# Reassignment of the PSUM banks that stage the turned convolution weights, with a reordering of GpSimd set-up work

A Trainium2 kernel in raw Bass, reviewed for correctness before it was run.

## The reference

~~~python
import numpy as np
import jax
import jax.numpy as jnp
def _softmax(x, axis=-1):
    return jax.nn.softmax(x, axis=axis)
def _gelu(x):
    return jax.nn.gelu(x, approximate=True)
def _silu(x):
    return jax.nn.silu(x)
def _sigmoid(x):
    return jax.nn.sigmoid(x)
def _layernorm(x, axis=-1, eps=1e-05):
    m = jnp.mean(x, axis=axis, keepdims=True)
    v = jnp.var(x, axis=axis, keepdims=True)
    return (x - m) / jnp.sqrt(v + eps)
def _scatter_add(tgt, idx, src, axis=0):
    return tgt.at[idx].add(src)
def _segment_sum(src, seg, n):
    return jax.ops.segment_sum(src, seg, n)
kernel_name = 'mk_adaln_ffn_d2_seqx_r8_d0916f'
def setup_inputs(seed: int=0):
    np.random.seed(seed)
    _w = jnp.asarray
    def _rec_inputs():
        import jax
        import jax.numpy as jnp
        _rk = jax.random.key(seed)
        x = -0.000125 + 0.9999 * jax.random.normal(jax.random.fold_in(_rk, 1), (32, 32, 512), jnp.float32)
        _lenS = 32 - jax.random.randint(jax.random.fold_in(_rk, 7), (32,), 0, max(1, 32 // 4) + 1, jnp.int32)
        _lenS2 = 32 - jax.random.randint(jax.random.fold_in(_rk, 8), (32,), 0, max(1, 32 // 4) + 1, jnp.int32)
        cond_128 = 0.0061147 + 1.02565 * jax.random.normal(jax.random.fold_in(_rk, 11), (32, 128), jnp.float32)
        fside_S_0 = -0.022604 + 0.987366 * jax.random.normal(jax.random.fold_in(_rk, 12), (32,), jnp.float32)
        return (x, cond_128, fside_S_0)
    x, cond_128, fside_S_0 = _rec_inputs()
    def _L0_cond_setup():
        import jax, jax.numpy as jnp
        import numpy as np
        from jax import lax
        N, C_IN, L = (32, 32, 512)
        C_OUT, K, GROUPS = (32, 9, 4)
        C_DIM, PAD, STRIDE = (128, 4, 1)
        key = jax.random.key(seed)
        k1, k2, k3, k4, k5 = jax.random.split(key, 5)
        x = jax.random.normal(k1, (N, C_IN, L), dtype=jnp.float32)
        c = jax.random.normal(k2, (N, C_DIM), dtype=jnp.float32)
        weight = jax.random.normal(k3, (C_OUT, C_IN // GROUPS, K), dtype=jnp.float32)
        c_weight = jax.random.normal(k4, (C_OUT, C_DIM), dtype=jnp.float32)
        bias = jax.random.normal(k5, (C_OUT,), dtype=jnp.float32)
        return {'x': x, 'c': c, 'weight': weight, 'c_weight': c_weight, 'bias': bias}
    _L0_cond_all = _L0_cond_setup()
    _L0_cond_in = {k: v for k, v in _L0_cond_all.items() if k in ('weight', 'c_weight')}
    del _L0_cond_all
    def _L0_ffn_setup():
        import jax, jax.numpy as jnp
        import numpy as np
        HID, INT, LAT, NE, K = (512, 1024, 256, 8, 2)
        LN_EPS = 1e-05
        def _layernorm(x, gamma, beta):
            mu = jnp.mean(x, axis=-1, keepdims=True)
            var = jnp.var(x, axis=-1, keepdims=True)
            return (x - mu) * jax.lax.rsqrt(var + LN_EPS) * gamma + beta
        key = jax.random.key(seed)
        ks = jax.random.split(key, 8)
        s = lambda d: 1.0 / np.sqrt(d)
        return {'hidden_states': jax.random.normal(ks[0], (4, 256, HID), jnp.float32), 'gate_w': jax.random.normal(ks[1], (HID, NE), jnp.float32) * s(HID), 'up_w': jax.random.normal(ks[2], (HID, INT), jnp.float32) * s(HID), 'down_w': jax.random.normal(ks[3], (INT, HID), jnp.float32) * s(INT), 'fc1_w': jax.random.normal(ks[4], (HID, LAT), jnp.float32) * s(HID), 'fc2_w': jax.random.normal(ks[5], (LAT, HID), jnp.float32) * s(LAT), 'expert_w': jax.random.normal(ks[6], (LAT, LAT), jnp.float32), 'ln_gamma': jnp.ones((HID,), jnp.float32), 'ln_beta': jnp.zeros((HID,), jnp.float32)}
    _L0_ffn_all = _L0_ffn_setup()
    _L0_ffn_in = {k: v for k, v in _L0_ffn_all.items() if k in ('gate_w', 'up_w', 'down_w', 'fc1_w', 'fc2_w', 'expert_w', 'ln_gamma', 'ln_beta')}
    del _L0_ffn_all
    def _L1_cond_setup():
        import jax, jax.numpy as jnp
        import numpy as np
        K = 8
        T = 1.0
        D_EMBD = 128
        IN_C = 32
        OUT_C = 32
        BS = 32
        H = 512
        HID = 128
        key = jax.random.key(seed)
        ks = jax.random.split(key, 10)
        s = lambda fan_in: 1.0 / np.sqrt(fan_in)
        return {'x': jax.random.normal(ks[0], (BS, IN_C, H), dtype=jnp.float32), 'embedding': jax.random.normal(ks[1], (BS, D_EMBD), dtype=jnp.float32), 'W0': jax.random.normal(ks[2], (D_EMBD, HID), dtype=jnp.float32) * s(D_EMBD), 'b0': jnp.zeros((HID,), dtype=jnp.float32), 'W1': jax.random.normal(ks[3], (HID, HID), dtype=jnp.float32) * s(HID), 'b1': jnp.zeros((HID,), dtype=jnp.float32), 'W2': jax.random.normal(ks[4], (HID, K), dtype=jnp.float32) * s(HID), 'b2': jnp.zeros((K,), dtype=jnp.float32), 'weight': jax.random.normal(ks[5], (K, OUT_C, IN_C, 1), dtype=jnp.float32) * s(IN_C), 'bias_k': jax.random.normal(ks[6], (K, OUT_C), dtype=jnp.float32) * 0.1}
    _L1_cond_all = _L1_cond_setup()
    _L1_cond_in = {k: v for k, v in _L1_cond_all.items() if k in ('W0', 'b0', 'W1', 'b1', 'W2', 'b2', 'weight', 'bias_k')}
    del _L1_cond_all
    def _L1_ffn_setup():
        import jax, jax.numpy as jnp
        import numpy as np
        import math
        E, DK, R = (8, 32, 16)
        SCALING = 16.0 / 16.0
        key = jax.random.key(seed)
        ks = jax.random.split(key, 7)
        Bt, S, Din, Dout = (4, 256, 512, 512)
        x = jax.random.normal(ks[0], (Bt, S, Din), jnp.float32)
        W = jax.random.normal(ks[1], (Dout, Din), jnp.float32) * 0.02
        b = jnp.zeros((Dout,), jnp.float32)
        Wq = jax.random.normal(ks[2], (E * DK, Din), jnp.float32) * 0.02
        Wk = jax.random.normal(ks[3], (E * DK, Din), jnp.float32) * 0.02
        A = jax.random.normal(ks[4], (E, R, Din), jnp.float32) * 0.02
        Bm = jax.random.normal(ks[5], (E, Dout, R), jnp.float32) * 0.02
        return {'x': x, 'W': W, 'b': b, 'Wq': Wq, 'Wk': Wk, 'A': A, 'Bm': Bm}
    _L1_ffn_all = _L1_ffn_setup()
    _L1_ffn_in = {k: v for k, v in _L1_ffn_all.items() if k in ('W', 'b', 'Wq', 'Wk', 'A', 'Bm')}
    del _L1_ffn_all
    return {'x': x, 'cond_128': cond_128, 'fside_S_0': fside_S_0, 'L0_cond_weight': _L0_cond_in['weight'], 'L0_cond_c_weight': _L0_cond_in['c_weight'], 'L0_ffn_gate_w': _L0_ffn_in['gate_w'], 'L0_ffn_up_w': _L0_ffn_in['up_w'], 'L0_ffn_down_w': _L0_ffn_in['down_w'], 'L0_ffn_fc1_w': _L0_ffn_in['fc1_w'], 'L0_ffn_fc2_w': _L0_ffn_in['fc2_w'], 'L0_ffn_expert_w': _L0_ffn_in['expert_w'], 'L0_ffn_ln_gamma': _L0_ffn_in['ln_gamma'], 'L0_ffn_ln_beta': _L0_ffn_in['ln_beta'], 'L1_cond_W0': _L1_cond_in['W0'], 'L1_cond_b0': _L1_cond_in['b0'], 'L1_cond_W1': _L1_cond_in['W1'], 'L1_cond_b1': _L1_cond_in['b1'], 'L1_cond_W2': _L1_cond_in['W2'], 'L1_cond_b2': _L1_cond_in['b2'], 'L1_cond_weight': _L1_cond_in['weight'], 'L1_cond_bias_k': _L1_cond_in['bias_k'], 'L1_ffn_W': _L1_ffn_in['W'], 'L1_ffn_b': _L1_ffn_in['b'], 'L1_ffn_Wq': _L1_ffn_in['Wq'], 'L1_ffn_Wk': _L1_ffn_in['Wk'], 'L1_ffn_A': _L1_ffn_in['A'], 'L1_ffn_Bm': _L1_ffn_in['Bm']}
def reference(x, cond_128, fside_S_0, L0_cond_weight, L0_cond_c_weight, L0_ffn_gate_w, L0_ffn_up_w, L0_ffn_down_w, L0_ffn_fc1_w, L0_ffn_fc2_w, L0_ffn_expert_w, L0_ffn_ln_gamma, L0_ffn_ln_beta, L1_cond_W0, L1_cond_b0, L1_cond_W1, L1_cond_b1, L1_cond_W2, L1_cond_b2, L1_cond_weight, L1_cond_bias_k, L1_ffn_W, L1_ffn_b, L1_ffn_Wq, L1_ffn_Wk, L1_ffn_A, L1_ffn_Bm):
    import jax
    import jax.numpy as jnp
    def _L0_cond_ref(x, c, weight, c_weight, bias):
        import jax, jax.numpy as jnp
        import numpy as np
        from jax import lax
        N, C_IN, L = (32, 32, 512)
        C_OUT, K, GROUPS = (32, 9, 4)
        C_DIM, PAD, STRIDE = (128, 4, 1)
        out = lax.conv_general_dilated(x, weight, window_strides=(STRIDE,), padding=[(PAD, PAD)], dimension_numbers=('NCH', 'OIH', 'NCH'), feature_group_count=GROUPS)
        ctx = jnp.einsum('nd,od->no', c, c_weight)
        out = out + ctx[:, :, None] + bias[None, :, None]
        return out
    def _L0_ffn_ref(hidden_states, gate_w, up_w, down_w, fc1_w, fc2_w, expert_w, ln_gamma, ln_beta):
        import jax, jax.numpy as jnp
        import numpy as np
        HID, INT, LAT, NE, K = (512, 1024, 256, 8, 2)
        LN_EPS = 1e-05
        def _layernorm(x, gamma, beta):
            mu = jnp.mean(x, axis=-1, keepdims=True)
            var = jnp.var(x, axis=-1, keepdims=True)
            return (x - mu) * jax.lax.rsqrt(var + LN_EPS) * gamma + beta
        logits = jnp.einsum('bsh,he->bse', hidden_states, gate_w)
        routing_weights, selected_experts = jax.lax.top_k(logits, K)
        h = jax.nn.relu(jnp.einsum('bsh,hi->bsi', hidden_states, up_w)) ** 2
        shared_out = jnp.einsum('bsi,ih->bsh', h, down_w)
        x_latent = jnp.einsum('bsh,hl->bsl', hidden_states, fc1_w)
        expert_out = jnp.einsum('bsl,lm->bsm', x_latent, expert_w)
        moe_out = expert_out * jnp.sum(routing_weights, axis=-1, keepdims=True)
        routed_out = jnp.einsum('bsl,lh->bsh', moe_out, fc2_w)
        return _layernorm(shared_out + routed_out, ln_gamma, ln_beta)
    def _L1_cond_ref(x, embedding, W0, b0, W1, b1, W2, b2, weight, bias_k):
        import jax, jax.numpy as jnp
        import numpy as np
        K = 8
        T = 1.0
        D_EMBD = 128
        IN_C = 32
        OUT_C = 32
        BS = 32
        H = 512
        HID = 128
        h = jax.nn.gelu(embedding @ W0 + b0, approximate=False)
        h = jax.nn.gelu(h @ W1 + b1, approximate=False)
        att = jax.nn.softmax((h @ W2 + b2) / T, axis=-1)
        agg_w = jnp.einsum('bk,koi->boi', att, weight[..., 0])
        agg_b = att @ bias_k
        out = jnp.einsum('boi,bih->boh', agg_w, x) + agg_b[:, :, None]
        return out
    def _L1_ffn_ref(x, W, b, Wq, Wk, A, Bm):
        import jax, jax.numpy as jnp
        import numpy as np
        import math
        E, DK, R = (8, 32, 16)
        SCALING = 16.0 / 16.0
        Bt, S, Din = x.shape
        result = jnp.einsum('bsi,oi->bso', x, W) + b
        q = jnp.einsum('bsi,ni->bsn', x, Wq).reshape(Bt, S, E, DK)
        k = jnp.einsum('bsi,ni->bsn', x, Wk).reshape(Bt, S, E, DK)
        scores = jnp.einsum('bsed,bsed->bse', q, k) / math.sqrt(DK)
        w = jax.nn.softmax(scores, axis=-1)
        h = jnp.einsum('bsi,eri->bser', x, A)
        combined = jnp.einsum('bse,bser,eor->bso', w, h, Bm) * SCALING
        return result + combined
    x = x + _L0_ffn_ref(_L0_cond_ref(x, cond_128, L0_cond_weight, L0_cond_c_weight, fside_S_0), L0_ffn_gate_w, L0_ffn_up_w, L0_ffn_down_w, L0_ffn_fc1_w, L0_ffn_fc2_w, L0_ffn_expert_w, L0_ffn_ln_gamma, L0_ffn_ln_beta)
    x = x + _L1_ffn_ref(_L1_cond_ref(x, cond_128, L1_cond_W0, L1_cond_b0, L1_cond_W1, L1_cond_b1, L1_cond_W2, L1_cond_b2, L1_cond_weight, L1_cond_bias_k), L1_ffn_W, L1_ffn_b, L1_ffn_Wq, L1_ffn_Wk, L1_ffn_A, L1_ffn_Bm)
    return x
_drawn_inputs = setup_inputs
def setup_inputs(seed=0):
    import zlib
    import numpy as np
    out = dict(_drawn_inputs(seed))
    spreads = {'L0_ffn_ln_gamma': (1.0, 0.2),
     'L0_ffn_ln_beta': (0.0, 0.1),
     'L1_cond_b0': (0.0, 0.8),
     'L1_cond_b1': (0.0, 0.8),
     'L1_cond_b2': (0.0, 0.623),
     'L1_ffn_b': (0.0, 0.1)}
    factors = {'L1_cond_bias_k': 5.069,
     'L1_ffn_Wq': 8.0,
     'L1_ffn_Wk': 8.0,
     'L1_ffn_A': 8.0,
     'L1_ffn_Bm': 8.0}
    for name, (base, spread) in spreads.items():
        noise = np.random.default_rng([zlib.crc32(name.encode()), seed]).standard_normal(out[name].shape)
        drawn = base * np.exp(spread * noise) if base else spread * noise
        out[name] = jnp.asarray(drawn.astype(out[name].dtype))
    for name, factor in factors.items():
        out[name] = (out[name] * factor).astype(out[name].dtype)
    return out
~~~

## The kernel before

This version failed with a data race:

~~~text
PsumBankConflict: PSUM bank conflict (core 0): Activation READ(PS) and the earlier PE WRITE(PS) both use PSUM bank 7, partitions 0-31, and nothing orders them: the earlier instruction is PE instruction #19 and engine Activation is only synchronized with PE instructions through #11. Two engines may not access one 2048-byte PSUM bank within the same 32-partition quadrant at the same time, reads included and whether or not their bytes overlap (here partitions 0-127 on PE and 0-127 on Activation): the bank is one single-ported RAM per partition and the hardware does not arbitrate. On trn2 the NEFF runs to completion and NRT reports TRAINIUM_NC_ERROR_TYPE_PSUM_COLLISION (NRT_EXEC_COMPLETED_WITH_ERR, code 1004), a colliding read can return corrupted data and a colliding Activation or DVE write is mostly dropped; measured for every pairing of a PE write, an Activation read or write and a DVE read or write in one block, clean across quadrants and across banks. Order the two with a semaphore wait, or put them on different banks. (neuron-cc's scheduler fences such pairs, in a pass concourse does not run; Tile serializes the accesses to each PSUM bank.)
Prior Instruction I-1214 :  PE Matmult out=[dt.float32@PS_set+3936:[[4096, 128], [1, 64]]] in=[dt.float32@ident_set:[[128, 64], [1, 64]], dt.float32@wc_pad_set+256:[[480, 64], [1, 128]]] start_tensor_calc=True stop_tensor_calc=True is_transpose=True tile_size=(64, 128) tile_position=(0, 0)  update:S[s_wcT]++1
[cut]
~~~

Parts that the change does not touch are left out, as marked.

~~~python
import math
from contextlib import ExitStack
import concourse.bass as bass
from concourse import mybir
F32 = mybir.dt.float32
F32R = mybir.dt.float32r
ALU = mybir.AluOpType
ACT = mybir.ActivationFunctionType
AX_X = mybir.AxisListType.X
P = 128
BANK = 512
def bass_adaln_ffn(
    nc: bass.Bass,
    x: bass.AP,
    cond_128: bass.AP,
    fside_S_0: bass.AP,
    L0_cond_weight: bass.AP,
    L0_cond_c_weight: bass.AP,
    L0_ffn_gate_w: bass.AP,
    L0_ffn_up_w: bass.AP,
    L0_ffn_down_w: bass.AP,
    L0_ffn_fc1_w: bass.AP,
# ... lines 23 to 41 left out
):
    N, C, L = x.shape
    CD = cond_128.shape[1]
    INT = L0_ffn_up_w.shape[1]
    LAT = L0_ffn_fc1_w.shape[1]
    NE = L0_ffn_gate_w.shape[1]
    KT = L0_cond_weight.shape[2]
    CG = L0_cond_weight.shape[1]
    KE, CHID = L1_cond_W2.shape[1], L1_cond_W0.shape[1]
    E, R, _ = L1_ffn_A.shape
    DK = L1_ffn_Wq.shape[0] // E
    EPS = 1e-5
    SPT = P // C
    TILES = N // SPT
    HALVES = 2
    TPH = TILES // HALVES
    NPH = N // HALVES
    TOKH = TPH * P
    PH = L // P
    IC = INT // P
    LC = LAT // P
    G = C // CG
    QW = E * DK
    HH = E * R // 2
    EH = E // 2
    QKW = QW + HH
    NWIN = 3
    XW = P + 2
    NR = 3
    SCALE = 1.0 / math.sqrt(DK)
    assert L == BANK and TOKH == BANK and PH == 4 and C == 32 and KT == 9 and 2 * QKW == 640
    xt_dram = x.rearrange("(t s) c l -> (s c) t l", s=SPT)
    out_dram = out.rearrange("(t s) c l -> (s c) t l", s=SPT)
    ctx_rows = nc.dram_tensor("ctx_rows", [N // 2, C], F32, kind="Internal").ap()
    mix_rows = nc.dram_tensor("mix_rows", [N, C], F32, kind="Internal").ap()
    sum_rows = nc.dram_tensor("sum_rows", [HALVES, P, TPH], F32, kind="Internal").ap()
    with ExitStack() as ctx:
        def sb(name, shape, dt=F32, scope=ctx):
            return scope.enter_context(nc.sbuf_tensor(name, shape, dt))
        def sem(name):
            return ctx.enter_context(nc.semaphore(name))
        PS = ctx.enter_context(nc.psum_tensor("PS", [P, 8, BANK], F32))
        D = [PS[:, b, :] for b in range(4)]
        U = [PS[:, 4, :], PS[:, 5, :]]
        M = [PS[:, 6, :], PS[:, 7, :]]
        QK = [(U[0], U[1]), (M[0], M[1])]
        ident = sb("ident", [P, P])
        ones_r = sb("ones_r", [P, P], F32R)
        ones = sb("ones", [P, P])
        X = sb("X", [P, TILES, L])
        XS = sb("XS", [P, NPH, XW])
        wconv = sb("wconv", [P, NWIN, P])
        up_hi = sb("up_hi", [P, IC, PH, P], F32R)
        up_lo = sb("up_lo", [P, IC, PH, P], F32R)
        dn_hi = sb("dn_hi", [P, IC, L], F32R)
        dn_lo = sb("dn_lo", [P, IC, L], F32R)
        fc_hi = sb("fc_hi", [P, PH, LAT], F32R)
        fc_lo = sb("fc_lo", [P, PH, LAT], F32R)
        ex_hi = sb("ex_hi", [P, LC, L], F32R)
        ex_lo = sb("ex_lo", [P, LC, L], F32R)
        gate_hl = sb("gate_hl", [P, PH, P], F32R)
        gate = sb("gate", [P, PH, NE])
        logit = sb("logit", [P, TPH, NE])
        gamma = sb("gamma", [P, L])
        rowb = sb("rowb", [P, L])
        B0 = sb("B0", [P, TOKH])
        B1 = sb("B1", [P, N * C])
        BD = sb("BD", [P, TILES, P])
        H_hi = sb("H_hi", [P, PH, TOKH], F32R)
        H_lo = sb("H_lo", [P, PH, TOKH], F32R)
        tf = sb("tf", [P, 2, PH, P])
        sbc = sb("sbc", [P, TOKH])
        top = sb("top", [P, TPH, 8])
        ssum = sb("ssum", [P, TPH])
        st6 = sb("st6", [P, 2, 6])
        mv = sb("mv", [P, TPH, 2])
        ve = sb("ve", [P, TPH])
        nhalf = sb("nhalf", [P, 1])
        rstd = sb("rstd", [P, TPH])
        sb("spare", [P, 40])
        qk_raw = sb("qk_raw", [P, PH, 2, QW])
        qs = sb("qs", [P, QW])
        pr = sb("pr", [P, QW])
        hw = sb("hw", [P, P])
        hwT_hi = sb("hwT_hi", [P, 2, P], F32R)
        hwT_lo = sb("hwT_lo", [P, 2, P], F32R)
        sm = sb("sm", [P, 2, 4, E])
        cT = sb("cT", [CD, 4, N])
        aggb = sb("aggb", [N, C])
        attT3 = sb("attT3", [96, N], F32R)
        attT2 = sb("attT2", [KE, 2 * N])[:, 0:N]
        turn2 = sb("turn2", [2 * N, N])
        bk = sb("bk", [KE, C])
# ... lines 135 to 153 left out
        with ExitStack() as raw:
            up_raw = sb("up_raw", [P, PH, INT], F32, raw)
            dn_raw = sb("dn_raw", [P, IC, L], F32, raw)
            fc_raw = sb("fc_raw", [P, PH, LAT], F32, raw)
            fc2 = sb("fc2", [P, LC, L], F32, raw)
        qkT_hi = sb("qkT_hi", [P, PH, 2, QKW], F32R)
        qkT_lo = sb("qkT_lo", [P, PH, 2, QKW], F32R)
# ... lines 161 to 165 left out
        tflat = tf[:].rearrange("p a b c -> p (a b c)")
        cond = fc2[:].rearrange("p c l -> p (c l)")
        glog = cond[0:2 * NE, 512:512 + TOKH]
        W0, W1, W2 = cond[:, 0:CHID], cond[:, CHID:2 * CHID], cond[:, 256:256 + KE]
# ... lines 170 to 179 left out
        b_raw = tflat[:, L:2 * L]
        fc2_hi, fc2_lo = dn_lo[:, 4:6, :], dn_lo[:, 6:8, :]
        exT_hi, exT_lo = (t.rearrange("p (c m) -> p c m", c=LC) for t in (ex_lo[:, 0, :], ex_lo[:, 1, :]))
        ld_c = sem("ld_c")
# ... lines 184 to 217 left out
        s_wcT = sem("s_wcT")
        s_wconv = sem("s_wconv")
        s_ctxw = sem("s_ctxw")
        s_B0 = sem("s_B0")
        s_exTp = sem("s_exTp")
        s_exTh = sem("s_exTh")
        s_exT = sem("s_exT")
        s_fc2h = sem("s_fc2h")
        s_fc2 = sem("s_fc2")
        s_E2p = sem("s_E2p")
        s_E2h = sem("s_E2h")
# ... lines 229 to 310 left out
        NG = 2 * PH + 2
# ... lines 312 to 350 left out
        XPARTS = [(0, 1), (1, 2), (2, TPH), (TPH, TILES)]
        XV = [10, 10, 10, 10]
# ... lines 353 to 357 left out
        def phase_copy(eng, s, j, t0, t1):
# ... lines 359 to 362 left out
            if eng is nc.vector:
                return nc.vector.tensor_copy(dst, src)
            return nc.scalar.activation(dst, src, ACT.Copy)
        @block.sync
        def _(sp):
# ... lines 368 to 375 left out
            sp.dma_start(fsb[:], fside_S_0.partition_broadcast(2 * N)).then_inc(ld_fs, 16)
            sp.dma_start(fc2[:], L0_ffn_fc2_w.rearrange("(c p) l -> p c l", p=P)).then_inc(ld_fc2, 16)
            sp.dma_start(gate[:], L0_ffn_gate_w.rearrange("(m p) e -> m p e", p=PH)).then_inc(ld_gate, 16)
            upv = L0_ffn_up_w.rearrange("(m p) i -> m p i", p=PH)
# ... lines 380 to 390 left out
            sp.dma_start(ctx_rows, rows[N // 2:N]).then_inc(s_ctxw, 16)
            sp.wait_ge(s_fc2, 1)
            for dst, src in ((W0, L1_cond_W0), (W1, L1_cond_W1), (W2, L1_cond_W2), (bk[:], L1_cond_bias_k)):
                sp.dma_start(dst, src).then_inc(ld_cond, 16)
# ... lines 395 to 414 left out
            load_blocks(a_raw, L1_ffn_A.rearrange("e r l -> (e r) l"), ld_ab)
            epb = C // R
            for a in range(PH):
                for e in range(epb):
                    bv = L1_ffn_Bm[a * epb + e].rearrange("(j c) r -> c j r", c=C)
                    sp.dma_start(b_raw[C * a:C * (a + 1)].rearrange("c (j e r) -> c j e r", e=epb, r=R)[:, :, e], bv)\
                        .then_inc(ld_ab, 16)
            sp.wait_ge(s_aggb, 1)
            sp.dma_start(mix_rows, aggb[:]).then_inc(s_mixw, 16)
            sp.wait_ge(s_mixw, 16)
            sp.dma_start(B1[:], mix_rows.rearrange("n o -> (n o)").partition_broadcast(P)).then_inc(s_B1, 16)
            sp.wait_ge(s_xb, TILES)
            sp.dma_start(rowb[:], L1_ffn_b.partition_broadcast(P)).then_inc(ld_b, 16)
            for T in range(TILES):
                sp.wait_ge(s_fin, T + 1)
                ls = slice(0, L if T < TILES - 1 else L // 2)
                sp.dma_start(out_dram[:, T, ls], X[:, T, ls]).then_inc(s_out, 16)
            sp.wait_ge(s_out, 16 * (TILES + 1))
        @block.gpsimd
        def _(pool):
            nc.gpsimd.memset(ident[:], 0.0).then_inc(s_ident, 1)
            nc.gpsimd.memset(wc_pad[:], 0.0).then_inc(s_zero, 1)
            pool.wait_ge(s_ident, 1)
            nc.gpsimd.affine_select(out=ident[:], in_=ident[:], compare_op=ALU.not_equal, fill=1.0, base=0,
                                    pattern=[[-1, P]], channel_multiplier=1).then_inc(s_ident, 1)
            nc.gpsimd.memset(gmask[:], 1.0).then_inc(s_gmask, 1)
            pool.wait_ge(s_gmask, 1)
            nc.gpsimd.affine_select(out=gmask[:], in_=gmask[:], compare_op=ALU.is_ge, fill=0.0, base=0,
                                    pattern=[[-CG, G]], channel_multiplier=1).then_inc(s_gmask, 1)
            pool.wait_ge(s_gmask, 2)
            nc.gpsimd.affine_select(out=gmask[:], in_=gmask[:], compare_op=ALU.is_ge, fill=0.0, base=CG - 1,
                                    pattern=[[CG, G]], channel_multiplier=-1).then_inc(s_gmask, 1)
            nc.gpsimd.memset(XS[:, :, 0:1], 0.0)
            nc.gpsimd.memset(XS[:, :, XW - 1:XW], 0.0).then_inc(s_zero, 1)
            nc.gpsimd.memset(turn2[:], 0.0).then_inc(s_turn2, 1)
            pool.wait_ge(s_turn2, 1)
            nc.gpsimd.affine_select(out=turn2[:], in_=turn2[:], compare_op=ALU.not_equal, fill=1.0, base=0,
                                    pattern=[[-1, N]], channel_multiplier=1).then_inc(s_turn2, 1)
            pool.wait_ge(s_turn2, 2)
            nc.gpsimd.affine_select(out=turn2[:], in_=turn2[:], compare_op=ALU.not_equal, fill=1.0, base=-N,
                                    pattern=[[-1, N]], channel_multiplier=1).then_inc(s_turn2, 1)
            nc.gpsimd.memset(nhalf[:], -0.5).then_inc(s_foldz, 1)
            pool.wait_ge(xs_v, 9)
            pool.wait_ge(s_foldz, 1)
            nc.gpsimd.memset(fold128[2 * N:P].bitcast(mybir.dt.uint32), 0).then_inc(s_foldz, 1)
            pool.wait_ge(s_foldz, 2)
            nc.gpsimd.memset(gate_hl[:].bitcast(mybir.dt.uint32), 0).then_inc(s_gatez, 1)
            nc.gpsimd.memset(tflat[0:96], 0.0).then_inc(s_wkz, 1)
            pool.wait_ge(s_fc2h, 1)
            nc.gpsimd.tensor_tensor(fc2_lo, fc2[:], fc2_hi.bitcast(F32), ALU.subtract).then_inc(s_fc2, 1)
            pool.wait_ge(s_fc2, 1)
            nc.gpsimd.memset(cond[0:N, 384:384 + 96], 0.0).then_inc(s_att3, 1)
            nc.gpsimd.memset(BD[:], 0.0).then_inc(s_zero, 1)
            pool.wait_ge(s_fch, 1)
            nc.gpsimd.tensor_tensor(fc_lo[:], fc_raw[:], fc_hi[:].bitcast(F32), ALU.subtract).then_inc(s_fc, 1)
            def split_dn(c):
                pool.wait_ge(s_dnh, c + 1)
                nc.gpsimd.tensor_tensor(dn_lo[:, c, :], dn_raw[:, c, :], dn_hi[:, c, :].bitcast(F32),
                                        ALU.subtract).then_inc(s_dn, 1)
            split_dn(0)
            def add_beta(T):
                if T == 0:
                    pool.wait_ge(ld_gb, 32)
                if T % TPH == 0:
                    pool.wait_ge(xs_v, 9 + T // TPH)
                    pool.wait_ge(xs_a, 6 + T // TPH)
                nc.gpsimd.tensor_tensor(X[:, T, :], X[:, T, :], rowb[:], ALU.add).then_inc(s_xb, 1)
            def norm_scale(T):
                t = T % TPH
                pool.wait_ge(s_mv, T + 1)
                if T >= TPH:
                    pool.wait_ge(s_x1, T - TPH + 1)
                nc.gpsimd.tensor_scalar(ve[:, t:t + 1], mv[:, t, 1:2], EPS, 1.0, ALU.add, ALU.mult)\
                    .then_inc(s_ve, 1)
                pool.wait_ge(s_ve, T + 1)
                nc.gpsimd.tensor_tensor(rstd[:, t:t + 1], ve[:, t:t + 1], nhalf[:], ALU.pow).then_inc(s_rstd, 1)
            def add_bias(h):
                for t in range(TPH):
                    T = h * TPH + t
                    pool.wait_ge(s_yp, T + 1)
                    nc.gpsimd.tensor_tensor(X[:, T, :], X[:, T, :], rowb[:], ALU.add).then_inc(s_x1b, 1)
            def group_split(g):
                pool.wait_ge(s_wgh, g + 1)
                nc.gpsimd.tensor_tensor(wg_dst(g, False), wg_turned(g), wg_dst(g, True).bitcast(F32), ALU.subtract)\
                    .then_inc(s_wg, 1)
            for c in range(1, IC):
                split_dn(c)
                if 3 <= c < 3 + TPH:
                    add_beta(c - 3)
                for g in groups_after(0, c):
                    group_split(g)
            for T in range(TPH):
                norm_scale(T)
            pool.wait_ge(s_zero, 3)
            pool.wait_ge(s_agg, 2)
            for s in range(SPT):
                if s:
                    pool.wait_ge(s_BD, s)
                nc.gpsimd.tensor_copy(BD[C * s:C * (s + 1), :, C * s:C * (s + 1)],
                                      agg.rearrange("p o (t s) -> p s t o", s=SPT)[:, s]).then_inc(s_BD, 1)
            pool.wait_ge(s_BD, SPT)
            for T in range(TPH, TILES):
                add_beta(T)
            for g in range(G0, NG):
                group_split(g)
            for T in range(TPH, TILES):
                norm_scale(T)
            pool.wait_ge(ld_b, 16)
            add_bias(0)
            add_bias(1)
        @block.scalar
        def _(act):
            act.dma_start(wc_nat[:], L0_cond_weight).then_inc(ld_wc, 16)
            act.dma_start(cc_nat[N:N + C], L0_cond_c_weight).then_inc(ld_c, 16)
            act.wait_ge(s_ones, 1)
            nc.scalar.activation(ones_r[:], ones[:], ACT.Copy).then_inc(s_ones, 1)
            def shift_copies(i):
                act.wait_ge(ld_x[i], 16)
                for q in range(XV[i], SPT * PH):
                    s, j = divmod(q, PH)
                    last = phase_copy(nc.scalar, s, j, *XPARTS[i])
                    if i < 3 and q == 11:
                        last.then_inc(xs_a, 1)
                    if i == 0 and q == 11:
                        for a in range(NWIN):
                            act.wait_ge(s_wcT, a + 1)
                            nc.scalar.activation(wconv[:, a], M[1][:, a * P:(a + 1) * P], ACT.Copy).then_inc(s_wconv, 1)
                last.then_inc(xs_a, 1)
            def split_up(c):
                act.wait_ge(ld_up[c // (IC // 2)], 16)
                nc.scalar.activation(up_hi[:, c], up_raw[:, :, c * P:(c + 1) * P], ACT.Copy).then_inc(s_uph, 1)
            def split_dn(c):
                act.wait_ge(ld_dn[c // (IC // 2)], 16)
                nc.scalar.activation(dn_hi[:, c, :], dn_raw[:, c, :], ACT.Copy).then_inc(s_dnh, 1)
            def split_H(T):
                t = T % TPH
                hs = slice(t * P, (t + 1) * P)
                if T < TPH:
                    act.wait_ge(s_conv, T + 1)
                    nc.scalar.activation(H_hi[:, :, hs].rearrange("m p (n o) -> m p n o", o=C),
                                         conv_bank(T).rearrange("m (n p o) -> m p n o", n=SPT, p=PH),
                                         ACT.Copy).then_inc(s_Hh, 1)
                    return
                act.wait_ge(s_tf, T - TPH + 1)
                nc.scalar.activation(H_hi[:, :, hs], tf[:, T % 2], ACT.Copy).then_inc(s_Hh, 1)
            def up_relu(i):
                act.wait_ge(s_upp, i + 1)
                if i == 0:
                    act.wait_ge(s_ctxw, 16)
                if i:
                    act.wait_ge(s_sq, i)
                nc.scalar.activation(relu[:], U[i % 2], ACT.Relu).then_inc(s_relu, 1)
            def up_split(i):
                act.wait_ge(s_sq, i + 1)
                if i >= NR:
                    down_done(act, i - NR)
                nc.scalar.activation(R_hi[i % NR], U[i % 2], ACT.Copy).then_inc(s_Rh, 1)
            def store_sums(h):
                act.wait_ge(s_sum, h + 1)
                act.dma_start(sum_rows[h], ssum[:]).then_inc(s_sumw, 16)
            def spread_sums(h):
                act.wait_ge(s_sumw, 16 * (h + 1))
                if h:
                    act.wait_ge(s_lats, LC)
                act.dma_start(sbc[:], sum_rows[h].rearrange("p t -> (p t)").partition_broadcast(P)).then_inc(s_sb, 16)
            def gate_copy(h):
                act.wait_ge(s_gT, h + 1)
                if h:
                    act.wait_ge(s_gp, h)
                else:
                    act.wait_ge(s_fc2, 1)
                nc.scalar.activation(glog, M[0][0:2 * NE, :], ACT.Copy).then_inc(s_gTs, 1)
            def lat_split(n):
                act.wait_ge(s_lats, n + 1)
                nc.scalar.activation(lat_hi[:, n % LC], M[(n + 1) % LC], ACT.Copy).then_inc(s_lath, 1)
            def group_split(g):
                act.wait_ge(s_wgt, g + 1)
                nc.scalar.activation(wg_dst(g, True), wg_turned(g), ACT.Copy).then_inc(s_wgh, 1)
            for i in range(3):
                shift_copies(i)
            act.wait_ge(ld_fc2, 16)
            nc.scalar.activation(fc2_hi, fc2[:], ACT.Copy).then_inc(s_fc2h, 1)
            act.wait_ge(s_exTp, 1)
            nc.scalar.activation(exT_hi.rearrange("p c m -> p (c m)"), D[1], ACT.Copy).then_inc(s_exTh, 1)
            split_up(0)
            split_up(1)
# ... lines 601 to 605 left out
            act.wait_ge(s_gatez, 1)
            nc.scalar.activation(gate_hl[:, :, 0:NE], gate[:], ACT.Copy).then_inc(s_gateh, 1)
            split_up(2)
            for i in range(LC):
                act.wait_ge(s_E2p, i + 1)
                nc.scalar.activation(ex_hi[:, i, :], D[i], ACT.Copy).then_inc(s_E2h, 1)
            act.wait_ge(ld_fc, 16)
            nc.scalar.activation(fc_hi[:], fc_raw[:], ACT.Copy).then_inc(s_fch, 1)
            split_up(3)
            split_up(4)
# ... lines 616 to 622 left out
            def split_wk():
                act.wait_ge(ld_wk, 48)
                act.wait_ge(s_down, 3)
                nc.scalar.activation(wk3, wk, ACT.Copy).then_inc(s_wkh, 1)
            def copy_attT():
                act.wait_ge(s_aTp, 1)
                nc.scalar.activation(attT3[:], M[0][0:96, 0:N], ACT.Copy).then_inc(s_aT, 1)
                nc.scalar.activation(attT2[:], M[0][0:KE, 0:N], ACT.Copy).then_inc(s_aT, 1)
            for h in range(HALVES):
                i0 = h * IC
# ... lines 633 to 675 left out
            def y_split(T):
                t = T % TPH
                act.wait_ge(s_yb, T + 1)
                nc.scalar.activation(H_hi[:, :, t * P:(t + 1) * P],
                                     mix_bank(T), ACT.Copy).then_inc(s_Yh, 1)
            def q_copy(T):
                act.wait_ge(s_qkp, T + 1)
                if T:
                    act.wait_ge(s_pr, T)
                nc.scalar.activation(qs[:], QK[T % 2][0][:, 0:QW], ACT.Copy).then_inc(s_q, 1)
            def exp_scores(T):
                act.wait_ge(s_nmx, T + 1)
                nc.scalar.activation(sm[:, T % 2, 2, :], sm[:, T % 2, 0, :], ACT.Exp, scale=SCALE,
                                     bias=sm[:, T % 2, 1, 1:2], accum_out=sm[:, T % 2, 3, 0:1]).then_inc(s_e, 1)
            def hw_split(T):
                act.wait_ge(s_hwp, T + 1)
                if T >= 2:
                    act.wait_ge(s_res, T - 1)
                nc.scalar.activation(hwT_hi[:, T % 2], QK[T % 2][0][:, 0:P], ACT.Copy).then_inc(s_hwh, 1)
            y_split(0)
            y_split(1)
# ... lines 697 to 719 left out
        def _(dve):
# ... lines 721 to 728 left out
            def split_up(c):
                dve.wait_ge(s_uph, c + 1)
                nc.vector.tensor_tensor(up_lo[:, c], up_raw[:, :, c * P:(c + 1) * P], up_hi[:, c].bitcast(F32),
                                        ALU.subtract).then_inc(s_up, 1)
            def add_ctx(T):
                dve.wait_ge(s_conv, T + 1)
# ... lines 735 to 743 left out
            def split_H(T):
# ... lines 745 to 747 left out
                if T < TPH:
                    nc.vector.tensor_tensor(H_lo[:, :, hs].rearrange("m p (n o) -> m p n o", o=C),
                                            conv_bank(T).rearrange("m (n p o) -> m p n o", n=SPT, p=PH),
                                            H_hi[:, :, hs].bitcast(F32).rearrange("m p (n o) -> m p n o", o=C),
                                            ALU.subtract).then_inc(s_H, 1)
                    return
                nc.vector.tensor_tensor(H_lo[:, :, hs], tf[:, T % 2], H_hi[:, :, hs].bitcast(F32),
                                        ALU.subtract).then_inc(s_H, 1)
            def gate_sum(h):
                dve.wait_ge(s_gp, h + 1)
# ... lines 758 to 771 left out
            def up_split(i):
                dve.wait_ge(s_Rh, i + 1)
                nc.vector.tensor_tensor(R_lo[i % NR], U[i % 2], R_hi[i % NR].bitcast(F32),
                                        ALU.subtract).then_inc(s_R, 1)
            def lat_scale(n):
                dve.wait_ge(s_latp, n + 1)
# ... lines 778 to 780 left out
            def lat_split(n):
                dve.wait_ge(s_lath, n + 1)
                nc.vector.tensor_tensor(lat_lo[:, n % LC], M[(n + 1) % LC], lat_hi[:, n % LC].bitcast(F32),
                                        ALU.subtract).then_inc(s_lat, 1)
            def turn_group(g):
                if g == 0:
# ... lines 787 to 800 left out
            def norm_stats(T):
# ... lines 802 to 810 left out
                nc.vector.scalar_tensor_tensor(D[T % TPH], D[T % TPH], mv[:, T % TPH, 0:1], gamma[:],
                                               ALU.subtract, ALU.mult).then_inc(s_cen, 1)
            def norm_apply(T):
                dve.wait_ge(s_rstd, T + 1)
# ... lines 815 to 837 left out
            nc.vector.tensor_tensor(rows_hl[N:2 * N], rows[N:2 * N], rows_hl[N:2 * N].bitcast(F32),
                                    ALU.subtract).then_inc(s_ctx, 1)
            dve.wait_ge(s_ctx, 3)
            dve.wait_ge(s_turn2, 3)
# ... lines 842 to 845 left out
            nc.vector.tensor_tensor(exT_lo.rearrange("p c m -> p (c m)"), D[1],
                                    exT_hi.rearrange("p c m -> p (c m)").bitcast(F32), ALU.subtract).then_inc(s_exT, 1)
            split_up(0)
            split_up(1)
# ... lines 850 to 854 left out
            nc.vector.tensor_tensor(gate_hl[:, :, NE:2 * NE], gate[:], gate_hl[:, :, 0:NE].bitcast(F32),
                                    ALU.subtract).then_inc(s_gate, 1)
            split_up(2)
            def split_E2():
                dve.wait_ge(s_E2p, LC)
                for i in range(LC):
                    dve.wait_ge(s_E2h, i + 1)
                    nc.vector.tensor_tensor(ex_lo[:, i, :], D[i], ex_hi[:, i, :].bitcast(F32),
                                            ALU.subtract).then_inc(s_E2, 1)
            def att_scores():
                dve.wait_ge(s_lgp, 1)
# ... lines 866 to 868 left out
                dve.wait_ge(s_att, 2)
                nc.vector.tensor_scalar(att[:, 1, :], att[:, 0, :], att[:, 3, 1:2], None, ALU.subtract)\
                    .then_inc(s_att, 1)
            def att_weights():
# ... lines 873 to 878 left out
            def split_wk():
                dve.wait_ge(s_wkh, 1)
                nc.vector.tensor_tensor(wk3[32:64], wk[32:64], wk3[32:64].bitcast(F32), ALU.subtract).then_inc(s_wk, 1)
            def split_attT():
                dve.wait_ge(s_aT, 1)
                nc.vector.tensor_tensor(attT3[64:96], M[0][64:96, 0:N], attT3[64:96].bitcast(F32),
                                        ALU.subtract).then_inc(s_aTl, 1)
            def copy_aggb():
                dve.wait_ge(s_aggbp, 1)
# ... lines 888 to 952 left out
            def y_split(T):
                hs = slice(T % TPH * P, (T % TPH + 1) * P)
                dve.wait_ge(s_Yh, T + 1)
                nc.vector.tensor_tensor(H_lo[:, :, hs], mix_bank(T), H_hi[:, :, hs].bitcast(F32),
                                        ALU.subtract).then_inc(s_Y, 1)
            def scores(T):
                s = sm[:, T % 2]
# ... lines 960 to 980 left out
            def hw_split(T):
                dve.wait_ge(s_hwh, T + 1)
                nc.vector.tensor_tensor(hwT_lo[:, T % 2], QK[T % 2][0][:, 0:P], hwT_hi[:, T % 2].bitcast(F32),
                                        ALU.subtract).then_inc(s_hwT, 1)
            def finish(T):
                dve.wait_ge(s_res, T + 1)
# ... lines 987 to 1035 left out
            finish_halves(d)
        @block.tensor
        def _(pe):
            def mm3(o, lh, ll, rh, rl, start, stop):
                nc.tensor.matmul(o, lh, rh, start=start, stop=False)
                nc.tensor.matmul(o, lh, rl, start=False, stop=False)
                return nc.tensor.matmul(o, ll, rh, start=False, stop=stop)
            def conv(T, samples=range(SPT)):
                if T == TPH:
# ... lines 1045 to 1050 left out
                for s in samples:
                    for sem_, n in xs_ready(T, s):
                        pe.wait_ge(sem_, n)
                    for a in range(NWIN):
                        if T == 0 and s == 0:
                            pe.wait_ge(s_wconv, a + 1)
                        last = nc.tensor.matmul(conv_bank(T)[:, s * P:(s + 1) * P],
                                                XS[:, T % TPH * SPT + s, a:a + P], wconv[:, a],
                                                start=(a == 0 and (T >= TPH or s == 0)),
                                                stop=(T >= TPH and a == NWIN - 1))
                if T >= TPH:
                    last.then_inc(s_conv, 1)
            def conv_bias(T):
                if T == 0:
                    pe.wait_ge(s_ones, 2)
                    pe.wait_ge(s_rows, 1)
                    pe.wait_ge(s_foldz, 2)
                nc.tensor.matmul(conv_bank(T).rearrange("m (n p o) -> m n p o", n=SPT, p=PH), ones_r[:],
                                 fold128[:, T * SPT:(T + 1) * SPT, :].unsqueeze(2).broadcast_to([P, SPT, PH, C]),
                                 start=False, stop=True).then_inc(s_conv, 1)
            def gate_rows(h):
# ... lines 1072 to 1075 left out
                for p in range(PH):
                    nc.tensor.matmul(M[0], gate_hl[:, p], H_hi[:, p], start=(p == 0), stop=False)
                    last = nc.tensor.matmul(M[0], gate_hl[:, p], H_lo[:, p], start=False, stop=(p == PH - 1))
                last.then_inc(s_gT, 1)
            def gate_logits(h):
# ... lines 1081 to 1083 left out
                for t in range(TPH):
                    last = nc.tensor.transpose(M[1][:, t * 2 * NE:(t + 1) * 2 * NE],
                                               glog[:, t * P:(t + 1) * P], ident[0:2 * NE, 0:2 * NE])
                last.then_inc(s_gp, 1)
# ... lines 1088 to 1136 left out
            def mix(T):
# ... lines 1138 to 1146 left out
                for p in range(PH):
                    last = nc.tensor.matmul(mix_bank(T)[:, p, :], X[:, T, p * P:(p + 1) * P], BD[:, T],
                                            start=True, stop=True)
                last.then_inc(s_yp, 1)
# ... lines 1151 to 1158 left out
                    for p in range(PH):
                        last = mm3(QK[T % 2][a][:, 0:QKW], H_hi[:, p, ts], H_lo[:, p, ts],
                                   qkT_hi[:, p, a], qkT_lo[:, p, a], p == 0, p == PH - 1)
                last.then_inc(s_qkp, 1)
            def dense(T, parts=range(PH)):
                ts = slice(T % TPH * P, (T % TPH + 1) * P)
                if T < 2:
                    pe.wait_ge(s_x1, TPH + T + 1)
                for p in parts:
                    mm3(D[T % TPH], H_hi[:, p, ts], H_lo[:, p, ts], wT_hi[:, p], wT_lo[:, p], p == 0, False)
            def turn_hw(T):
                pe.wait_ge(s_hw, T + 1)
                nc.tensor.transpose(QK[T % 2][0][:, 0:P], hw[:], ident[:]).then_inc(s_hwp, 1)
            def combine(T):
                pe.wait_ge(s_hwT, T + 1)
                mm3(D[T % TPH], hwT_hi[:, T % 2], hwT_lo[:, T % 2], bT_hi[:], bT_lo[:], False, True)\
                    .then_inc(s_res, 1)
            def dense_half(T, i):
                ts = slice(T % TPH * P, (T % TPH + 1) * P)
                ls = slice(i * L // 2, (i + 1) * L // 2)
                if i:
                    pe.wait_ge(s_fin, TILES - TPH + 1)
                for p in range(PH):
                    mm3(last_half(i), H_hi[:, p, ts], H_lo[:, p, ts], wT_hi[:, p, ls], wT_lo[:, p, ls], p == 0, False)
            def combine_half(T, i):
                ls = slice(i * L // 2, (i + 1) * L // 2)
                pe.wait_ge(s_hwT, T + 1)
                mm3(last_half(i), hwT_hi[:, T % 2], hwT_lo[:, T % 2], bT_hi[:, ls], bT_lo[:, ls], False, True)\
                    .then_inc(s_res, 1)
            def turn_expert():
                pe.wait_ge(ld_ex, 16)
                for mc in range(LC):
                    for lc in range(LC):
                        last = nc.tensor.transpose(D[1][:, mc * LAT + lc * P:mc * LAT + (lc + 1) * P],
                                                   exraw[:, lc, mc * P:(mc + 1) * P], ident[:])
                last.then_inc(s_exTp, 1)
            def warm(n, w=P):
                for _ in range(n):
                    nc.tensor.matmul(D[0][:, 0:w], ones[:], ones[:, 0:w], start=True, stop=True)
            pe.wait_ge(s_ones, 1)
            warm(7)
            pe.wait_ge(s_ident, 2)
            pe.wait_ge(s_wcp, 1)
            for a in range(NWIN):
                for p in range(PH):
                    k0 = PH - 1 + PH * a - p
                    o0 = a * P + p * C
                    last = nc.tensor.transpose(M[1][:, o0:o0 + 2 * C],
                                               wc_pad[:, k0:k0 + PH, :].rearrange("p k c -> p (k c)"),
                                               ident[0:2 * C, 0:2 * C])
                last.then_inc(s_wcT, 1)
            pe.wait_ge(ld_c, 32)
            nc.tensor.transpose(M[0][:, 0:2 * N], cc_nat[:], ident[0:2 * N, 0:2 * N]).then_inc(s_cTp, 1)
            pe.wait_ge(s_zero, 2)
            conv(0)
            conv(1)
            turn_expert()
            for s in range(SPT):
                conv(2, [s])
                conv(3, [s])
                if s == 1:
                    pe.wait_ge(s_cT, 1)
                    nc.tensor.matmul(M[0][:, 64:64 + C], cT[:].rearrange("d a n -> d (a n)"), cwT[:],
                                     start=True, stop=True).then_inc(s_ctxp, 1)
            for t in range(TPH):
                conv_bias(t)
            pe.wait_ge(s_exT, 1)
            pe.wait_ge(s_fc2, 1)
            for lc in range(LC):
                for mc in range(LC):
                    ms = slice(lc * P, (lc + 1) * P)
                    last = mm3(D[lc], exT_hi[:, mc, ms], exT_lo[:, mc, ms], fc2_hi[:, mc], fc2_lo[:, mc],
                               mc == 0, mc == LC - 1)
                last.then_inc(s_E2p, 1)
            def turn_att():
                pe.wait_ge(s_att, 5)
                nc.tensor.transpose(M[0][0:96, 0:N], att3[:].rearrange("n b k -> n (b k)"), ident[0:N, 0:N])\
                    .then_inc(s_aTp, 1)
            def mixing():
                pe.wait_ge(s_aT, 2)
                pe.wait_ge(s_aTl, 1)
                pe.wait_ge(s_R, IC)
                nc.tensor.matmul(U[1][0:N, 0:C], attT2[:], bk[:],
                                 start=True, stop=True).then_inc(s_aggbp, 1)
                pe.wait_ge(s_wk, 1)
                wf = wk3.rearrange("k o i -> k (o i)")
                for b in range(2):
                    last = nc.tensor.matmul(M[b][0:N, :], attT3[:], wf[:, b * BANK:(b + 1) * BANK],
                                            start=True, stop=True)
                last.then_inc(s_AGp, 1)
            def conditioning(c):
                if c == 2:
                    pe.wait_ge(ld_cond, 16 * 7)
                    nc.tensor.matmul(M[0][:, 0:N], W0, cT[:, 0], start=True, stop=True).then_inc(s_c1p, 1)
                elif c == 3:
                    pe.wait_ge(s_c1, 1)
                    nc.tensor.matmul(M[0][:, 0:N], W1, h1, start=True, stop=True).then_inc(s_c2p, 1)
                elif c == 4:
                    pe.wait_ge(s_c2, 1)
                    nc.tensor.matmul(M[0][0:N, 0:KE], h2, W2, start=True, stop=True).then_inc(s_lgp, 1)
                elif c == 5:
                    turn_att()
# ... lines 1261 to 1315 left out
_INS = ['x', 'cond_128', 'fside_S_0', 'L0_cond_weight', 'L0_cond_c_weight', 'L0_ffn_gate_w', 'L0_ffn_up_w',
# ... lines 1317 to 1319 left out
_OUTS = [((32, 32, 512), 'float32')]
def kernel(**inputs):
# ... lines 1322 to 1327 left out
    for name in _INS:
        a = _np.ascontiguousarray(inputs[name])
        arrays[f"in_{name}_dram"] = a
        args.append(nc.dram_tensor(f"in_{name}_dram", a.shape, _mybir.dt.from_np(a.dtype), kind="ExternalInput").ap())
    for i, (shape, dtype) in enumerate(_OUTS):
        dt = _mybir.dt.from_np(_np.dtype(dtype))
        args.append(nc.dram_tensor(f"out_{i}_dram", shape, dt, kind="ExternalOutput").ap())
# ... lines 1335 to 1339 left out
~~~

## The change

The three turned windows of the convolution weight each get a PSUM bank of their own (`wc_bank = (M[1], U[1], D[1])`). TensorE can then turn window a+1 while ScalarE copies window a into `wconv`, with no bank shared between the two engines. The low half of the fc2 split also moves ahead of two GpSimd memsets. That lets the expert product and the conditioning loads, which wait on `s_fc2`, start sooner.

~~~diff
--- before.py
+++ after.py
@@ -84,8 +84,9 @@
         D = [PS[:, b, :] for b in range(4)]
         U = [PS[:, 4, :], PS[:, 5, :]]
         M = [PS[:, 6, :], PS[:, 7, :]]
         QK = [(U[0], U[1]), (M[0], M[1])]
+        wc_bank = (M[1], U[1], D[1])
         ident = sb("ident", [P, P])
         ones_r = sb("ones_r", [P, P], F32R)
         ones = sb("ones", [P, P])
         X = sb("X", [P, TILES, L])
@@ -457,12 +458,12 @@
             pool.wait_ge(xs_v, 9)
             pool.wait_ge(s_foldz, 1)
             nc.gpsimd.memset(fold128[2 * N:P].bitcast(mybir.dt.uint32), 0).then_inc(s_foldz, 1)
             pool.wait_ge(s_foldz, 2)
+            pool.wait_ge(s_fc2h, 1)
+            nc.gpsimd.tensor_tensor(fc2_lo, fc2[:], fc2_hi.bitcast(F32), ALU.subtract).then_inc(s_fc2, 1)
             nc.gpsimd.memset(gate_hl[:].bitcast(mybir.dt.uint32), 0).then_inc(s_gatez, 1)
             nc.gpsimd.memset(tflat[0:96], 0.0).then_inc(s_wkz, 1)
-            pool.wait_ge(s_fc2h, 1)
-            nc.gpsimd.tensor_tensor(fc2_lo, fc2[:], fc2_hi.bitcast(F32), ALU.subtract).then_inc(s_fc2, 1)
             pool.wait_ge(s_fc2, 1)
             nc.gpsimd.memset(cond[0:N, 384:384 + 96], 0.0).then_inc(s_att3, 1)
             nc.gpsimd.memset(BD[:], 0.0).then_inc(s_zero, 1)
             pool.wait_ge(s_fch, 1)
@@ -537,9 +538,9 @@
                         last.then_inc(xs_a, 1)
                     if i == 0 and q == 11:
                         for a in range(NWIN):
                             act.wait_ge(s_wcT, a + 1)
-                            nc.scalar.activation(wconv[:, a], M[1][:, a * P:(a + 1) * P], ACT.Copy).then_inc(s_wconv, 1)
+                            nc.scalar.activation(wconv[:, a], wc_bank[a][:, 0:P], ACT.Copy).then_inc(s_wconv, 1)
                 last.then_inc(xs_a, 1)
             def split_up(c):
                 act.wait_ge(ld_up[c // (IC // 2)], 16)
                 nc.scalar.activation(up_hi[:, c], up_raw[:, :, c * P:(c + 1) * P], ACT.Copy).then_inc(s_uph, 1)
@@ -1201,10 +1202,9 @@
             pe.wait_ge(s_wcp, 1)
             for a in range(NWIN):
                 for p in range(PH):
                     k0 = PH - 1 + PH * a - p
-                    o0 = a * P + p * C
-                    last = nc.tensor.transpose(M[1][:, o0:o0 + 2 * C],
+                    last = nc.tensor.transpose(wc_bank[a][:, p * C:(p + 2) * C],
                                                wc_pad[:, k0:k0 + PH, :].rearrange("p k c -> p (k c)"),
                                                ident[0:2 * C, 0:2 * C])
                 last.then_inc(s_wcT, 1)
             pe.wait_ge(ld_c, 32)
~~~

## The check

The check is the build for the chip, then a run in the instruction-level simulator with its race detector on. The run must end, and the outputs must be finite and agree with the reference within bounds. The ways it can end:

A. it passes
B. a data race: two accesses to the same memory (SBUF, PSUM or DRAM) that nothing orders, a PSUM bank conflict among them
C. a semaphore race: a wait that different increments can meet, or an increment or clear that is not ordered with a wait and can change what the wait sees
D. deadlock or hang: instructions wait on each other for ever, whether the build finds the cycle, the simulator stops, or the run times out
E. NaN or inf turns up in an output or on the way
F. wrong values: finite, but they differ from the reference by more than the check allows
G. a read of memory that was never written or still holds another tile's data, or an access out of bounds
H. the build refuses the kernel: no space, an operand or instruction that the hardware rules do not allow, or a check of the builder such as low-precision accumulation
I. the chip stops the program with an error

## The review, before the run

**Reported conflict, banks 7, 5 and 1.** The old code wrote windows 1 and 2 into bank 7 while ScalarE read window 0 there. Now window a lives in `wc_bank[a]`, bank 7, 5 or 1.
- TensorE increments `s_wcT` on the last transpose of each window. ScalarE waits `act.wait_ge(s_wcT, a + 1)`.
- The seven `warm` matmuls are followed by four transposes per window, so the increments sit on PE instructions 11, 15 and 19. Each ScalarE read is ordered after every write to its own bank. Later transposes go to other banks.

**Next writers of these banks.**
- The next PE write is the `cc_nat` transpose into `M[0]`, bank 6, which is not involved.
- `conv(0)` with s = 0 waits `s_wconv` 1, 2, 3 before its three windows. After the third wait all ScalarE reads are done, and everything later on PE is ordered behind them. That covers `conv(1)`, `turn_expert` into `D[1]`, and later uses of `U[1]` and `M[1]`.
- The narrow interval is the first two matmuls of `conv(0)`. They run with only one or two ScalarE copies known complete, so `conv_bank(0)` must be neither bank 5 nor bank 1.
- `conv_bank` is not shown. `D[1]` is ruled out, because `turn_expert` overwrites it before `conv_bias` finishes tile 0. `U[1]` cannot be ruled out from visible lines. An order starting at `U[0]` or `D[2]` would be safe. This place deserves the least trust.

**Written bits.** If one of the first four convolution banks is `U[1]`, it now holds stale transpose data in columns 0 to 159, with bits set in columns 96 to 159, those of the last transpose. For T < TPH, only s = 0, a = 0 uses `start`. The Trainium skill's PSUM page says such a matmul clears the bits of the whole 2 KiB bank on the quadrants written, here all four. Samples 1 to 3 therefore overwrite first, and stale columns 128 to 159 do not leak in.

**Layout and coverage.** The transposes write columns 0–63, 32–95, 64–127 and 96–159. The copy reads `0:P`, which is fully written. Block p ends with the first C columns of transpose p, as before. The old spill into the next window was overwritten; the new spill is never read. Column 159 stays inside the bank.

**GpSimd reorder, hang.** The pool now waits `s_fc2h` before raising `s_gatez` and `s_wkz`.
- ScalarE raises `s_fc2h` after `shift_copies(0..2)` and `ld_fc2`. Those need x parts 0 to 2, `s_wcT` and the fc2 load.
- `s_wcT` needs `s_ident` and `s_wcp`, which belong to the early weight set-up.
- ScalarE first waits on `s_gatez` after `split_up(1)`, past `s_fc2h`.
- The sync queue issues the fc2 load before it waits on `s_fc2`. No visible cycle results.

**GpSimd reorder, races.**
- The subtraction into `fc2_lo` has the same waits in front of it as before (`xs_v` 9, `s_foldz` 2, `s_fc2h` 1).
- The two memsets only gain a predecessor.
- What weakens is that `s_fc2` no longer implies the memsets are done. A reader of `gate_hl` needs `s_gatez`, and ScalarE has that wait. The `wk` loads into `tflat` need `s_wkz`. Their wait is in an elided part of the sync queue, but the semaphore has a dedicated increment for this.
- `pool.wait_ge(s_fc2, 1)` still precedes the memset of `cond`, so the reuse of fc2 stays ordered.

**Counts.** `s_wcT` and `s_wconv` each reach 3. `s_fc2`, `s_gatez` and `s_wkz` still reach 1, and `s_zero` still reaches 3. No semaphore gains or loses an increment.

**Neighbouring PSUM use.** `D[1]` goes PE, ScalarE (`s_exTp`), VectorE after `s_exTh`, then PE after `s_exT`. The expert product uses `D[0]` and `D[1]` with one `s_E2p` count per bank. Both are safe.

**Numerics.** The arithmetic is unchanged. The earlier run stopped near the start, so later parts were not exercised by that run, which leaves some residual risk.

Chances: A 82%, B 8%, C 1%, D 2%, E 1%, F 3%, G 1%, H 1%, I 1%.

Forecast: A

## The result

The version passed the check. It also gave the right result on a Trainium2 chip.

## Why

**The reported conflict.** The failed run names PE instruction #19 as the writer of bank 7, while ScalarE was synchronized with PE only through #11.
- The counts fit the code: `warm(7)` gives seven matmuls, then four transposes per window put the `s_wcT` increments on #11, #15 and #19.
- The printed write starts at element 3936. Bank 7 starts at 7 × 512 = 3584, and the difference of 352 is 2 × 128 + 3 × 32, the last transpose of window 2.
- So ScalarE, having waited for count 1, was allowed to read window 0 while PE was still filling windows 1 and 2 in the same bank.

**Why it is gone.** `wc_bank = (M[1], U[1], D[1])` puts the windows in banks 7, 5 and 1. The unchanged `act.wait_ge(s_wcT, a + 1)` now covers every window transpose that writes the bank being read. Rotating over two banks would not have been enough: with `M[1]` used for windows 0 and 2, #16 to #19 would again write bank 7 with only #11 known to the reader (not run).

**The next PE writes.**
- The transpose of `cc_nat` goes to `M[0]`, bank 6.
- `conv(0)` then executes `pe.wait_ge(s_wconv, a + 1)` before each of its first three matmuls. After the third wait all three ScalarE reads are over, and PE order carries that to `turn_expert`, which reuses `D[1]`.
- The first two matmuls are ordered behind only one or two copies. They need a `conv_bank(0)` that is neither bank 5 nor bank 1. Its definition is left out. `turn_expert` would destroy tile 0 if it were `D[1]`, and the race-free run speaks against `U[1]`.

**Layout.** The transposes write columns p·32 to p·32 + 63, so `0:P` is covered, and each later transpose overwrites the previous one's second half. The read and the write had to change together. Had the read kept `a * P` as its offset, window 1 would have been read from column 128 of its bank, past its four blocks: the spill of the last transpose, then columns that these transposes never write (not run).

**Leftover bits.** A convolution bank may hold turned weights with written bits set. For the early tiles `start=(a == 0 and (T >= TPH or s == 0))` makes the first matmul clear the whole bank on all four quadrants, as the Trainium skill's page on PSUM states. Samples 1 to 3 then overwrite first.

**The GpSimd order.** `s_gatez` and `s_wkz` now come after the wait on `s_fc2h`.
- In ScalarE's order, the increment of `s_fc2h` stands before `act.wait_ge(s_gatez, 1)`, so that wait forms no cycle between the two engines.
- A wait on `s_wkz` ahead of the fc2 load in the sync queue would have closed one. Some sync lines are left out, but the run ended.
- `s_fc2` no longer implies that the two memsets are done. The ScalarE write into `gate_hl` has its own wait on `s_gatez`.
- `pool.wait_ge(s_fc2, 1)` still stands before the memset of `cond`, which shares the memory of `fc2`.

**Not settled.** No run separates the bank change from the reorder. The printed conflict concerns the banks alone; whether the reorder mattered to correctness or speed is not shown.

## On a chip

A simulator pass does not fix what PSUM holds when a kernel starts on a chip; the Trainium skill's PSUM page says that within a runtime process data and written bits stay as the previous kernel left them, and the code meets this for the convolution banks by setting `start` on the first visible convolution matmul of each bank. The version was also run on a Trainium2 chip and gave the right result, but that result does not show every possible timing; the ordering rests on the semaphore waits in the code.

## The review in hindsight

The review forecast A and was right. The deciding step was the count "the increments sit on PE instructions 11, 15 and 19", which matches #11 and #19 in the tool message and shows that one bank per window closes the reported conflict. It then followed the banks to their next writers and found the narrow interval in the first two matmuls of `conv(0)`. It left that open because the definition of `conv_bank` is left out; the pass with the race detector on speaks against a conflict there.

One step is loose: "A reader of `gate_hl` needs `s_gatez`, and ScalarE has that wait." The visible ScalarE instruction writes `gate_hl[:, :, 0:NE]`, so its wait orders a write after the memset. The later readers depend on the chain through `s_gateh` and `s_gate`, part of which is left out.

## What to carry to other kernels

When one engine fills PSUM in pieces and another drains it piece by piece, count which writes each wait covers, and compare by bank and quadrant, not by column. A piece can be drained while the next is filled only if the next lies in another bank or another quadrant. After moving staging to new banks, follow each bank to its next writer, and check that the first matmul there clears the written bits. When work on an in-order queue is moved, check what each later increment now waits for and what the earlier one no longer implies.
